# A change to a kernel

A Trainium2 kernel in raw Bass. Each change is traced through the code before it is run; then its result is given, and at the end why.

## The inputs

From the reference program:

~~~python
kernel_name = 'mk_adaln_attn_ffn_d1_seqx_r4_2ea6de'
~~~

The reference program's inputs, by name, type and shape:

~~~text
x: float32 [8, 256, 1024]
itok_B_0_23: int32 [8]
itok_B_3_7: int32 [8]
L0_cond_W: float32 [1024, 1024]
L0_cond_b: float32 [1024]
L0_cond_lora_As: float32 [32, 1024, 16]
L0_cond_lora_Bs: float32 [32, 16, 1024]
L0_attn_w_q: float32 [1024, 1024]
L0_attn_w_k: float32 [1024, 256]
L0_attn_w_v: float32 [1024, 256]
L0_attn_w_o: float32 [1024, 1024]
L0_cond2_weight: float32 [8, 1024, 1024]
L0_ffn_router_w: float32 [4, 1024]
L0_ffn_A: float32 [4, 16, 1024]
L0_ffn_B: float32 [4, 1024, 16]
~~~

## The kernel

This version passes the check below. Parts that the changes do not touch are left out, as marked.

~~~python
from contextlib import ExitStack
import numpy as np
import concourse.bass as bass
from concourse import mybir
P = 128
B, T, D = 8, 256, 1024
KT = D // P
H, G, HD = 32, 8, 32
HG = H // G
NKV = G * HD
NQKV = D + 2 * NKV
R = 16
LORA_SCALE = 2.0
E = 4
ER = E * R
EC = ER + E
FFN_SCALE = 4.0
T2 = 2 * T
PAIRS = B // 2
# ... lines 20 to 26 left out
BLOCKS = ["k0", "q0", "q1", "q2", "v0", "v1", "q3", "k1", "q4", "q5", "q6", "q7"]
NB = len(BLOCKS)
CHUNKS = 3
CB = NB // CHUNKS
# ... lines 31 to 33 left out
def f(ap):
    return ap.bitcast(F32)
# ... lines 36 to 39 left out
R1 = R0 + 32768
R2 = R1 + 22528
# ... lines 42 to 44 left out
    def at(name, shape, dt, offset):
        return nc.alloc_sbuf_tensor_at(name, shape, dt, offset=offset)
    return at
def fold_stage(nc, sem, at, ctx, wq, id_sb, idx_sb, ones, W, Wqkv, bias, lora_BT, ident, idx, idx2_sb, idx2,
               b_scratch, bb_scratch):
    st = Stage()
    w_hi, w_lo = at("w_hi", [P, KT, D], F32R, R0), at("w_lo", [P, KT, D], F32R, R1)
    w_raw = at("w_raw", [P, KT, D], F32, R1)
    q_hi, q_lo = at("q_hi", [P, KT, 512], F32R, R1 + 32768), at("q_lo", [P, KT, 512], F32R, R1 + 49152)
    q_raw = at("q_raw", [P, KT, 512], F32, R1 + 49152)
    bt_hi, bt_lo = at("bt_hi", [P, KT, B, R], F32R, R1 + 65536), at("bt_lo", [P, KT, B, R], F32R, R1 + 69632)
    bt_raw = at("bt_raw", [P, B, KT, R], F32, R1 + 73728)
    bp = at("bp", [P, 2, 512], F32R, R1 + 73728)
    acc = at("acc", [P, 512], F32, R1 + 77824)
    brow = at("brow", [2, 512], F32R, R1 + 77824)
# ... lines 60 to 63 left out
    q_landed = [sem(f"q_landed{k}") for k in range(KT)]
# ... lines 65 to 73 left out
    st.w_used, st.tile_done, st.id_landed, st.idx_landed = w_used, tile_done, id_landed, idx_landed
    st.b_used, st.bias_done, st.bp_stored, st.brow_stored = b_used, bias_done, bp_stored, brow_stored
    st.tile_lo, st.bp_done, st.brow_done, st.ones_set = tile_lo, bp_done, brow_done, ones_set
    def by_batch(ap):
        return ap.rearrange("p k b r -> p b k r")
    def bank(j, m):
        return (m + 2 * j) % 8
    def sync(sp, ahead):
        def load_q(j, k):
            sp.dma_start(q_raw[:, k], Wqkv[k * P:(k + 1) * P, j * 512:(j + 1) * 512]).then_inc(q_landed[k], 16)
# ... lines 84 to 92 left out
        for j in range(CHUNKS):
# ... lines 94 to 102 left out
            for part in range(2):
                sp.dma_start(b_scratch[part, :, cols], f(bp[:, part])).then_inc(bp_stored, 16)
            sp.wait_ge(brow_done, j + 1)
            sp.dma_start(bb_scratch[:, cols], f(brow[:])).then_inc(brow_stored, 16)
    def gpsimd(pool):
        pool.memset(ones[:], 1.0).then_inc(ones_set, 1)
        pool.wait_ge(idx_landed, 32)
        for b in range(B):
            slot = pool.value_load(idx_sb[0:1, b:b + 1], min_val=0, max_val=31)
            pool.dma_start(bt_raw[:, b], lora_BT[bass.ds(slot, 1)].rearrange("s p k r -> p (s k) r")
                           ).then_inc(bt_landed, 16)
    def scalar(act, ahead):
        def split_q(j, k):
            act.wait_ge(q_landed[k], 16 * (j + 1))
            nc.scalar.activation(q_hi[:, k], q_raw[:, k], ACT.Copy).then_inc(q_hi_done, 1)
        for k in range(KT):
            split_q(0, k)
            act.wait_ge(w_landed[k], 16)
            nc.scalar.activation(w_hi[:, k], w_raw[:, k], ACT.Copy).then_inc(w_hi_done, 1)
        act.wait_ge(bt_landed, 16 * B)
        nc.scalar.activation(by_batch(bt_hi[:]), bt_raw[:], ACT.Copy).then_inc(bt_hi_done, 1)
        for j in range(CHUNKS):
            if j == CHUNKS - 1:
                ahead(act, False)
            for m in range(KT):
                act.wait_ge(tile_done, KT * j + m + 1)
                nc.scalar.activation(wq[:, CB * j:CB * (j + 1), 0, m * P:(m + 1) * P],
                                     psF[:, bank(j, m)].rearrange("p (u c) -> p u c", u=CB),
                                     ACT.Copy).then_inc(tile_hi, 1)
# ... lines 132 to 139 left out
            nc.scalar.activation(bp[:, 0], psF[:, bank(j, 0)], ACT.Copy).then_inc(bp_hi_done, 1)
            act.wait_ge(bias_done, j + 1)
            nc.scalar.activation(brow[:], psF[0:2, bank(j, 1)], ACT.Copy).then_inc(brow_hi_done, 1)
    def vector(dve, ahead):
        def split_q(j, k):
            dve.wait_ge(q_hi_done, KT * j + k + 1)
            dve.tensor_tensor(q_lo[:, k], q_raw[:, k], f(q_hi[:, k]), ALU.subtract).then_inc(q_lo_done, 1)
        def accumulate(j):
# ... lines 148 to 151 left out
            for k in range(KT):
                dve.wait_ge(q_lo_done, KT * j + k + 1)
                for part, q in enumerate((q_hi, q_lo)):
                    n = 2 * (KT * j + k) + part
                    if k == 0 and part == 0:
# ... lines 157 to 161 left out
        for k in range(KT):
            split_q(0, k)
            dve.wait_ge(w_hi_done, k + 1)
            dve.tensor_tensor(w_lo[:, k], w_raw[:, k], f(w_hi[:, k]), ALU.subtract).then_inc(w_lo_done, 1)
        dve.wait_ge(bt_hi_done, 1)
        dve.tensor_tensor(by_batch(bt_lo[:]), bt_raw[:], by_batch(f(bt_hi[:])), ALU.subtract).then_inc(bt_lo_done, 1)
        dve.wait_ge(id_landed, 16)
        for j in range(CHUNKS):
# ... lines 170 to 172 left out
            for m in range(KT):
                dve.wait_ge(tile_hi, KT * j + m + 1)
                units, cols = slice(CB * j, CB * (j + 1)), slice(m * P, (m + 1) * P)
                dve.tensor_tensor(wq[:, units, 1, cols], psF[:, bank(j, m)].rearrange("p (u c) -> p u c", u=CB),
                                  f(wq[:, units, 0, cols]), ALU.subtract).then_inc(tile_lo, 1)
# ... lines 178 to 183 left out
            dve.tensor_tensor(bp[:, 1], psF[:, bank(j, 0)], f(bp[:, 0]), ALU.subtract).then_inc(bp_done, 1)
            dve.wait_ge(brow_hi_done, j + 1)
            dve.scalar_tensor_tensor(brow[:], f(brow[:]), id_sb[0:2, 1:2], psF[0:2, bank(j, 1)],
                                     ALU.mult, ALU.subtract).then_inc(brow_done, 1)
    def tensor(pe):
        def first_row_tile():
            for i, (w, q) in enumerate(((w_hi, q_hi), (w_hi, q_lo), (w_lo, q_hi))):
# ... lines 191 to 193 left out
                elif i == 1:
# ... lines 195 to 197 left out
                for m in range(KT):
                    pe.matmul(psF[:, bank(0, m)], w[:, 0, m * P:(m + 1) * P], q[:, 0], start=(i == 0), stop=False)
        for j in range(CHUNKS):
            for k in range(KT):
# ... lines 202 to 207 left out
                for m in range(KT):
                    if j and k == 0:
                        if m < 6:
                            pe.wait_ge(tile_lo, KT * (j - 1) + m + 3)
                        elif m == 6:
# ... lines 213 to 215 left out
                    for i, (w, q) in enumerate(((w_hi, q_hi), (w_hi, q_lo), (w_lo, q_hi))):
                        mm = pe.matmul(psF[:, bank(j, m)], w[:, k, m * P:(m + 1) * P], q[:, k],
# ... lines 218 to 225 left out
            for k in range(KT):
                for i, (b, q) in enumerate(((bt_hi, q_hi), (bt_hi, q_lo), (bt_lo, q_hi))):
                    mm = pe.matmul(psF[:, bank(j, 0)], b[:, k].rearrange("p b r -> p (b r)"), q[:, k],
# ... lines 229 to 234 left out
            pe.matmul(psF[0:2, bank(j, 1)], ones[:, 0:2], acc[:], start=True, stop=True).then_inc(bias_done, 1)
    st.sync, st.gpsimd, st.scalar, st.vector, st.tensor = sync, gpsimd, scalar, vector, tensor
    return st
WORK = [
    ([], ["q2:0-4"]),
    (["v0"], ["q2:4-8"]),
# ... lines 241 to 262 stand in the diff
def work(n, part):
    for w in FIRST.get(n, WORK[n % STEPS])[part] if n < N else []:
        p = n // STEPS + (w[0] == "+")
        u, _, ks = w.lstrip("+").partition(":")
        first, end = (int(v) for v in ks.split("-")) if ks else (0, KT)
        if p < PAIRS:
# ... lines 269 to 292 stand in the diff
    u_stack = at("u_stack", [98, T2], F32R, R1 + 14336)
    b_stack = at("b_stack", [98, NQKV], F32R, R1 + 16384)
    k_stack = at("k_stack", [98, 2, G, T], F32R, R2)
    q_stack = at("q_stack", [98, QS, 2, HG, T], F32R, R2 + 16384)
    probs = at("probs", [P, KK, HG * T], F32, R2 + 40960)
    v_sb = at("v_sb", [P, 2, KK, G, HD], F32, R2 + 49152)
    nmax_rows = at("nmax_rows", [16, 2, P], F32, R2 + 53248)
    o_sb = at("o_sb", [P, 2, T], F32, R2 + 54272)
    rden = at("rden", [P, T], F32, R2 + 56320)
    psP = ctx.enter_context(nc.psum_tensor("psP", [P, 2, 512], F32))
    psS = ctx.enter_context(nc.psum_tensor("psS", [P, 2, 512], F32))
    psT = ctx.enter_context(nc.psum_tensor("psT", [P, 2, 512], F32))
# ... lines 305 to 318 stand in the diff
    rows_landed = [sem(f"rows_landed{i}") for i in range(2)]
    st_done, exp_done = sem("st_done"), sem("exp_done")
    sum_done, pv_done, rden_done, o_copied = sem("sum_done"), sem("pv_done"), sem("rden_done"), sem("o_copied")
    o_stored = [sem(f"o_stored{i}") for i in range(2)]
    st.proj_done, st.proj_act, st.proj_dve, st.s_max = proj_done, proj_act, proj_dve, s_max
# ... lines 324 to 329 stand in the diff
    def bank(p, u):
        return unit(p, u) % 2
    def load_x(sp, p, k):
        if p:
            sp.wait_ge(x_used, KT * (p - 1) + k + 1)
        elif k < KT - 1:
            sp.wait_ge(before.w_used, k + 1)
        else:
            sp.wait_ge(before.tile_done, CHUNKS * KT)
        sp.dma_start(both(x_raw[:, k, 1]), xT[2 * p:2 * p + 2, :, k].rearrange("b p t -> p b t")).then_inc(x_landed[k], 16)
# ... lines 340 to 348 stand in the diff
            act.wait_ge(filled, 1)
        for c in range(2):
            ins = nc.scalar.activation(a_stack[:, c, :, c * R:(c + 1) * R], a_raw[:, c], ACT.Copy)
        ins.then_inc(a_hi_done, 1)
    def split_a_lo(dve, p):
        dve.wait_ge(a_hi_done, p + 1)
        for c in range(2):
            ins = dve.tensor_tensor(a_stack[:, c, :, (2 + c) * R:(3 + c) * R], a_raw[:, c],
                                    f(a_stack[:, c, :, c * R:(c + 1) * R]), ALU.subtract)
        ins.then_inc(a_lo_done, 1)
# ... lines 359 to 366 left out
    def ahead_vector(dve, last):
        for k in [KT - 1] if last else range(KT - 1):
            split_x_lo(dve, 0, k)
        if not last:
            split_a_lo(dve, 0)
    def sync(sp):
        def load_b(p):
            if p:
                sp.wait_ge(proj_done, unit(p, "u"))
# ... lines 376 to 391 stand in the diff
            if 1 <= n <= N:
                _, _, c, slot = where(n - 1)
                sp.wait_ge(rows_done, n)
# ... lines 395 to 419 stand in the diff
        def load_a(p):
            for c in range(2):
                slot = pool.value_load(idx_sb[0:1, 2 * p + c:2 * p + c + 1], min_val=0, max_val=31)
                pool.dma_start(a_raw[:, c], lora_A[bass.ds(slot, 1)].rearrange("s p k r -> p (s k) r")
                               ).then_inc(a_landed, 16)
        pool.wait_ge(before.w_used, 6)
# ... lines 426 to 430 left out
        pool.wait_ge(before.bias_done, CHUNKS)
        pool.memset(f(k_stack[96:98]), 1.0).then_inc(filled, 1)
        for n in range(N):
            p, s = n // STEPS, n % STEPS
            if s == 2 and p + 1 < PAIRS:
                pool.wait_ge(u_lo_done, p + 1)
                load_a(p + 1)
            for hp in range(2):
                pool.wait_ge(exp_done, TILES * n + 2 * hp + 2)
                if n and hp == 0:
# ... lines 441 to 446 stand in the diff
            act.wait_ge(proj_done, unit(p, "u") + 1)
            nc.scalar.activation(u_t[:], psP[32:64, bank(p, "u")], ACT.Copy).then_inc(proj_act, 1)
            act.wait_ge(proj_dve, dve_unit(p, "u") + 1)
# ... lines 450 to 471 stand in the diff
            if p:
                act.wait_ge(pv_done, STEPS * p + c - 1)
            nc.scalar.activation(v_sb[:, c, t % 2], psP[:, bank(p, f"v{t}"), 0:NKV].rearrange("p (g d) -> p g d", g=G),
                                 ACT.Copy).then_inc(proj_act, 1)
# ... lines 476 to 483 stand in the diff
                act.wait_ge(pv_done, n)
            nc.scalar.activation(probs[:, i % 2, (i // 2) * 512:(i // 2 + 1) * 512], psT[:, i % 2],
                                 ACT.Exp, scale=ATT_SCALE).then_inc(exp_done, 1)
        def step(n):
            p, s = n // STEPS, n % STEPS
            more = n < N and p + 1 < PAIRS
# ... lines 490 to 507 stand in the diff
                exp(n - 2, 2)
# ... lines 509 to 518 stand in the diff
        act.wait_ge(filled, 3)
        for u in ("u", "k0", "q0"):
            evacuate(0, u)
# ... lines 522 to 548 stand in the diff
            dve.tensor_reduce(nmax[:, n % 2, 2 * hp:2 * hp + 2, qt], psS[:, i % 2].rearrange("p (h k) -> p h k", h=2),
                              AX.X, ALU.max, negate=True).then_inc(s_max, 1)
        def split_maxima(n):
            flat = nmax[:, n % 2].rearrange("p h q -> p (h q)")
            dve.wait_ge(s_max, TILES * (n + 1))
            dve.tensor_copy(nmax_parts[:, n % 2, 0:8], flat).then_inc(nmax_hi, 1)
            dve.wait_ge(nmax_hi, n + 1)
            dve.tensor_tensor(nmax_parts[:, n % 2, 8:16], flat, f(nmax_parts[:, n % 2, 0:8]),
                              ALU.subtract).then_inc(nmax_lo, 1)
# ... lines 558 to 561 left out
                dve.wait_ge(o_stored[n % 2], 16 * (n // 2))
            dve.wait_ge(rden_done, n + 1)
            dve.tensor_tensor(o_sb[:, n % 2], psO[:, 0], rden[:], ALU.mult).then_inc(o_copied, 1)
        def step(n):
            p, s = n // STEPS, n % STEPS
            more = n < N and p + 1 < PAIRS
# ... lines 568 to 577 stand in the diff
            if n < N:
# ... lines 579 to 594 stand in the diff
        dve.wait_ge(filled, 3)
        for u in ("u", "k0", "q0"):
            evacuate(0, u)
        for n in range(N + 3):
            step(n)
    def tensor(pe):
        def free(p, u):
            i = unit(p, u) - 2
            if i >= 0:
                pe.wait_ge(proj_act, i + 1)
                q, v = i // NS, SEQ[i % NS]
                if v in SEQ_DVE:
                    pe.wait_ge(proj_dve, dve_unit(q, v) + 1)
            else:
                pe.wait_ge(before.tile_lo, CHUNKS * KT)
        def project_u(p):
            free(p, "u")
            pe.wait_ge(a_lo_done, p + 1)
            out = psP[0:64, bank(p, "u")]
            for c in range(2):
# ... lines 615 to 621 stand in the diff
                              skip_group_check=True)
                    if k:
                        mm = pe.matmul(out[:, cols], a_stack[:, c, k], x[:, k, 0, cols], start=False,
                                       stop=(k == KT - 1))
            mm.then_inc(proj_done, 1)
        def low_rank_ready(p):
# ... lines 628 to 630 left out
        def project(p, u, first, end):
            if first == 0:
                free(p, u)
            i = BLOCKS.index(u)
            out = psP[:, bank(p, u)]
            for k in range(first, end):
                for n_, (w, part) in enumerate(((0, 0), (0, 1), (1, 0))):
                    mm = pe.matmul(out, wq[:, i, w, k * P:(k + 1) * P], x[:, k, part],
                                   start=(k == 0 and n_ == 0), stop=False)
                if u == "q7":
                    mm.then_inc(x_used, 1)
            if end == KT:
                if u == "k0":
                    low_rank_ready(p)
                pe.matmul(out, b_stack[:, i * P:(i + 1) * P], u_stack[:], start=False, stop=True).then_inc(proj_done, 1)
        def project_v(p, t):
            free(p, f"v{t}")
            i = BLOCKS.index("v0")
            out, toks = psP[:, bank(p, f"v{t}"), 0:NKV], slice(t * P, (t + 1) * P)
            for k in range(KT):
                for n_, (w, part) in enumerate(((0, 0), (0, 1), (1, 0))):
                    pe.matmul(out, x[:, k, part, toks], wq[:, i:i + 2, w, k * P:(k + 1) * P],
                              start=(k == 0 and n_ == 0), stop=False)
            pe.matmul(out, u_stack[:, toks], b_stack[:, i * P:(i + 2) * P], start=False, stop=True).then_inc(proj_done, 1)
        def run_work(n, part):
            for p, u, first, end in work(n, part):
                if u == "u":
                    project_u(p)
                elif u[0] == "v":
                    project_v(p, int(u[1]))
                else:
                    project(p, u, first, end)
            ahead.tensor(pe, n, part)
        def scores(n, i):
            p, g, c, slot = where(n)
            hp, qt = i // 2, i % 2
# ... lines 667 to 676 stand in the diff
                mm = pe.matmul(psS[:, i % 2, j * T:(j + 1) * T], q_stack[0:96, slot, c, 2 * hp + j, qt * P:(qt + 1) * P],
                               k_stack[0:96, c, g], start=True, stop=True)
            mm.then_inc(s_done, 1)
        def scores_t(n, i):
            p, g, c, slot = where(n)
            hp, kt = i // 2, i % 2
            if i == 0:
                pe.wait_ge(rows_landed[n % 2], 32 * (n // 2 + 1))
            if n or i >= 2:
                pe.wait_ge(exp_done, TILES * n + i - 1)
            pe.matmul(psT[:, kt], k_stack[0:98, c, g, kt * P:(kt + 1) * P],
                      q_stack[0:98, slot, c, 2 * hp:2 * hp + 2].rearrange("p h t -> p (h t)"),
                      start=True, stop=True).then_inc(st_done, 1)
        def outputs(n):
            p, g, c, _ = where(n)
            pe.wait_ge(exp_done, TILES * (n + 1))
            if n:
                pe.wait_ge(o_copied, n)
            if g == 0:
                pe.wait_ge(proj_act, unit(p, f"v{2 * c + 1}") + 1)
            for kt in range(KK):
                for h in range(HG):
                    pe.matmul(psO[HD * h:HD * h + HD, 0], v_sb[:, c, kt, g], probs[:, kt, h * T:(h + 1) * T],
                              start=(kt == 0), stop=(kt == KK - 1))
            pe.wait_ge(sum_done, 2 * (n + 1))
            for h in range(HG):
# ... lines 703 to 724 left out
            run_work(n, 1)
            if 2 <= n <= N + 1:
                scores_t(n - 2, 2)
                scores_t(n - 2, 3)
        project_u(0)
        project(0, "k0", 0, KT)
# ... lines 731 to 736 stand in the diff
def finish_stage(nc, sem, at, ctx, wq, id_sb, idx_sb, before, ahead, xT, oT, Wo, cond2, RA, ffn_B, outT):
    RAW, SPLIT = 4, 2
    ROWS_AT = [[0], [1], [2], [3], [4], [5], [6, 7], []]
# ... lines 740 to 751 stand in the diff
    ra_raw = at("ra_raw", [P, KT, EC], F32, R0)
    ra_hi, ra_lo = at("ra_hi", [P, KT, EC], F32R, R0 + 2176), at("ra_lo", [P, KT, EC], F32R, R0 + 4352)
    x_sb = at("x_sb", [P, 2, KT, T], F32, R0 + 8192)
    cond_raw, cond_lo = at("cond_raw", [P, RAW, D], F32, R1 + 4096), at("cond_lo", [P, RAW, D], F32R, R1 + 4096)
    cond_hi = at("cond_hi", [P, SPLIT, D], F32R, R0 + 24576)
    g_sb = at("g_sb", [EC, D], F32, R2 + 32768)
# ... lines 758 to 761 left out
    shift, gate, losses = (at(name, [P, 2, E], F32, R2 + 51040 + 32 * i) for i, name in enumerate(("shift", "gate", "losses")))
    top, gsum = (at(name, [P, 2], F32, R2 + 51136 + 32 * i) for i, name in enumerate(("top", "gsum")))
# ... lines 764 to 790 left out
    def o_part(c, part):
        return wq[:, 8 + 2 * c + part].rearrange("p w (k t) -> p (w k) t", t=T)
# ... lines 793 to 796 left out
            sp.wait_ge(wo_done, KT * (n - 1))
        sp.dma_start(o_land(n % 2), oT[n]).then_inc(o_landed[n % 2], 16)
    def load_x(sp, n):
        sp.dma_start(x_sb[:, n % 2], xT[n]).then_inc(x_landed[n % 2], 16)
    def ahead_sync(sp, n):
        s = n - LAST
# ... lines 803 to 814 stand in the diff
        if s == 13:
            load_x(sp, 1)
            load_o(sp, 1)
    def sync(sp):
        def store(n):
            for j in range(YT):
                sp.wait_ge(y_added, YT * n + j + 1)
                sp.dma_start(outT[n, :, 2 * j:2 * j + 2], x_sb[:, n % 2, 2 * j:2 * j + 2]).then_inc(stored, 16)
        sp.wait_ge(before.pv_done, N)
        sp.wait_ge(before.o_copied, N)
        for half in range(2):
            sp.dma_start(fb_raw[ER * half:ER * (half + 1)], ffn_B).then_inc(fb_landed, 16)
        for s in before.o_stored:
# ... lines 828 to 838 left out
    def load_cond(pool, n, ks):
        slot = pool.value_load(idx_sb[0:1, n:n + 1], min_val=0, max_val=7)
        for k in ks:
            if KT * n + k >= RAW:
                pool.wait_ge(cond_used, KT * n + k - RAW + 1)
            pool.dma_start(cond_raw[:, k % RAW], cond2[bass.ds(slot, 1), k].rearrange("s p d -> (s p) d")
# ... lines 845 to 848 left out
    def scale_hi(act, n):
        act.wait_ge(o_landed[n % 2], 16 * (n // 2 + 1))
        nc.scalar.activation(o_part(n % 2, 0), o_land(n % 2), ACT.Copy).then_inc(o_hi_done, 1)
    def scale_lo(dve, n):
        dve.wait_ge(o_hi_done, n + 1)
        dve.tensor_tensor(o_part(n % 2, 1), o_land(n % 2), f(o_part(n % 2, 0)), ALU.subtract).then_inc(o_lo_done, 1)
# ... lines 855 to 860 left out
    def w_o_tile(pe, n, m, ks):
        out = psW[:, m % 2, 0:T]
        if ks[0] == 0:
            if n == 0 and m < 2:
                pe.wait_ge(wo_lo_done, KT)
                pe.wait_ge(o_lo_done, 1)
                pe.wait_ge(before.proj_act, PAIRS * NS)
                pe.wait_ge(before.proj_dve, PAIRS * ND)
            else:
                pe.wait_ge(x2_done, KT * n + m - 1)
        for k in ks:
            for i, (w, o) in enumerate(((0, 0), (0, 1), (1, 0))):
# ... lines 873 to 876 left out
    def cond_row_hi(act, r):
# ... lines 878 to 880 left out
        nc.scalar.activation(cond_hi[:, r % SPLIT], cond_raw[:, r % RAW], ACT.Copy).then_inc(cond_hi_done, 1)
    def cond_row_lo(dve, r):
        dve.wait_ge(cond_hi_done, r + 1)
        dve.tensor_tensor(cond_lo[:, r % RAW], cond_raw[:, r % RAW], f(cond_hi[:, r % SPLIT]),
                          ALU.subtract).then_inc(cond_lo_done, 1)
    def cond_row(pe, n, k):
        r = KT * n + k
        pe.wait_ge(cond_lo_done, r + 1)
        if k == 0:
            if n == 0:
                pe.wait_ge(ra_lo_done, 1)
                pe.wait_ge(before.s_max, 4 * N)
            else:
                pe.wait_ge(g_copied, n)
        for i, (a, w) in enumerate(((ra_hi, cond_hi[:, r % SPLIT]), (ra_hi, cond_lo[:, r % RAW]),
                                    (ra_lo, cond_hi[:, r % SPLIT]))):
            for half in range(2):
                mm = pe.matmul(psG[0:EC, half], a[:, k], w[:, half * 512:(half + 1) * 512],
                               start=(k == 0 and i == 0), stop=(k == KT - 1 and i == 2))
        mm.then_inc(cond_used, 1)
    def ahead_scalar(act, n):
        s = n - LAST
        if s in WO_SPLIT:
# ... lines 904 to 910 stand in the diff
            nc.scalar.activation(ra_hi[:], ra_raw[:], ACT.Copy).then_inc(ra_hi_done, 1)
        for r in ROWS_SPLIT.get(s, ()):
# ... lines 913 to 919 stand in the diff
            residual(dve, 0, m)
        if part == 1 and s == 14:
            dve.wait_ge(ra_hi_done, 1)
            dve.tensor_tensor(ra_lo[:], ra_raw[:], f(ra_hi[:]), ALU.subtract).then_inc(ra_lo_done, 1)
        if part == 1:
            for r in ROWS_SPLIT.get(s, ()):
                cond_row_lo(dve, r)
    def ahead_gpsimd(pool, n):
        s = n - LAST
        if s in WO_SPLIT:
            k = WO_SPLIT[s]
# ... lines 931 to 937 stand in the diff
        if m is not None:
            w_o_tile(pe, 0, m, range(KT))
        k = ROWS_MULT.get((n - LAST, part))
        if k is not None:
            cond_row(pe, 0, k)
    def scalar(act):
# ... lines 944 to 948 left out
        def gated_part(n):
            act.wait_ge(gated_turned, n)
            nc.scalar.activation(gated_hi[:], psX[:, 1, 0:T], ACT.Copy, scale=FFN_SCALE).then_inc(gated_hi_done, 1)
        def batch(n):
            if n:
                gates(n)
# ... lines 955 to 961 stand in the diff
            if n == 0:
                act.wait_ge(fb_landed, 32)
                nc.scalar.activation(fb_stack[:], fb_raw[:], ACT.Copy).then_inc(fb_hi_done, 1)
            act.wait_ge(cond_used, KT * (n + 1))
            nc.scalar.activation(g_sb[:], psG[0:EC].rearrange("p a b -> p (a b)"), ACT.Copy).then_inc(g_copied, 1)
            if n + 1 < B:
                cond_row(KT * (n + 1))
                cond_row(KT * (n + 1) + 1)
        act.wait_ge(before.pv_done, N)
        act.wait_ge(before.o_copied, N)
# ... lines 972 to 975 left out
    def vector(dve):
        def cond_row(r):
            cond_row_lo(dve, r)
        def gates(n):
            done = [0]
            def step(ins):
                done[0] += 1
                ins.then_inc(chain, 1)
# ... lines 984 to 990 left out
            dve.tensor_tensor(shift[:], logit, wide(top[:]), ALU.subtract).then_inc(shifted, 1)
            for i in range(E - 1):
                ins = dve.tensor_tensor(beats[:, :, i], logit[:, :, i:i + 1].to_broadcast([P, 2, E]), logit, ALU.is_ge)
            step(ins)
# ... lines 995 to 997 left out
            step(dve.tensor_tensor(losses[:, :, 0:E - 1], losses[:, :, 0:E - 1], wins[:], ALU.subtract))
# ... lines 999 to 1004 left out
            for t in range(2):
                for copy in range(2):
                    ins = dve.tensor_tensor(gated[:, t, copy * ER:(copy + 1) * ER].rearrange("p (e r) -> p e r", e=E),
# ... lines 1008 to 1010 left out
            ins.then_inc(gated_done, 1)
        def gated_part(n):
            dve.wait_ge(gated_hi_done, n)
            dve.scalar_tensor_tensor(gated_lo[:], psX[:, 1, 0:T], FFN_SCALE, f(gated_hi[:]),
                                     ALU.mult, ALU.subtract).then_inc(gated_lo_done, 1)
# ... lines 1016 to 1023 left out
            dve.tensor_tensor(x_sb[:, c, 2 * j:2 * j + 2], x_sb[:, c, 2 * j:2 * j + 2],
                              psY[:, j % 2].rearrange("p (m t) -> p m t", m=2), ALU.add).then_inc(y_added, 1)
        def batch(n):
            if n:
                gates(n)
            for m in range(KT):
                if m == 7 and n:
# ... lines 1031 to 1037 stand in the diff
                if n == 0:
                    if m == 1:
                        for e in range(E):
                            ins = dve.memset(chosen[:, e:e + 1], e - 1.5)
                        for i in range(E - 1):
                            dve.memset(later[:, i, 0:i + 1], 0.0)
                            ins = dve.memset(later[:, i, i + 1:E], 1.0)
                        ins.then_inc(chain, 1)
# ... lines 1046 to 1053 left out
                if m == 6 and n == 0:
                    dve.wait_ge(fb_hi_done, 1)
                    dve.tensor_tensor(fb_stack[ER:P], fb_raw[ER:P], f(fb_stack[ER:P]),
                                      ALU.subtract).then_inc(fb_lo_done, 1)
# ... lines 1058 to 1066 left out
    def tensor(pe):
        def turn_g(n):
            if n == 0:
                pe.wait_ge(before.o_copied, N)
# ... lines 1071 to 1091 left out
        def y_tile(n, j):
            if j == 0:
                pe.wait_ge(gated_lo_done, n)
                if n == 1:
                    pe.wait_ge(fb_lo_done, 1)
            if j >= 2 or n > 1:
                pe.wait_ge(y_added, YT * (n - 1) + j - 1)
            for m in (2 * j, 2 * j + 1):
                for i, g in enumerate((gated_hi, gated_lo)):
                    mm = pe.matmul(psY[:, j % 2, (m % 2) * T:(m % 2 + 1) * T], fb_stack[:, m * P:(m + 1) * P], g[:],
# ... lines 1102 to 1108 stand in the diff
            turn_g(0)
            middle(0)
        def batch(n):
            pe.wait_ge(o_lo_done, n + 1)
            for m in range(KT):
                if m == 7:
# ... lines 1115 to 1117 left out
                elif n > 1 or m:
# ... lines 1119 to 1135 left out
    st.sync, st.gpsimd, st.scalar, st.vector, st.tensor = sync, gpsimd, scalar, vector, tensor
    return st
_INS = ["xT", "itok_A", "itok_C", "W", "bias", "lora_A", "lora_BT", "Wqkv", "Wo", "cond2", "RA", "ffn_B", "ident"]
def build(nc, a, outT):
    oT = nc.dram_tensor("o_scratch", (B, P, G, T), F32).ap()
    b_scratch = nc.dram_tensor("b_scratch", (2, P, NQKV), F32).ap()
    bb_scratch = nc.dram_tensor("bb_scratch", (2, NQKV), F32).ap()
    with ExitStack() as outer:
        def sem(name):
            return outer.enter_context(nc.semaphore(name))
        at = placer(nc)
# ... lines 1147 to 1150 left out
        nmax = at("nmax", [P, 2, HG, 2], F32, SMALL + 736)
        nmax_parts = at("nmax_parts", [P, 2, 2 * HG * 2], F32R, SMALL + 800)
# ... lines 1153 to 1188 left out
def kernel(x, itok_B_0_23, itok_B_3_7, L0_cond_W, L0_cond_b, L0_cond_lora_As, L0_cond_lora_Bs, L0_attn_w_q,
# ... lines 1190 to 1213 left out
    aps, sent = {}, {}
    for name in _INS:
        v = np.ascontiguousarray(arrays[name])
        sent[f"in_{name}"] = v
        aps[name] = nc.dram_tensor(f"in_{name}", v.shape, mybir.dt.from_np(v.dtype), kind="ExternalInput").ap()
    outT = nc.dram_tensor("outT", (B, P, KT, T), F32, kind="ExternalOutput").ap()
    build(nc, aps, outT)
    r = _run(nc, [sent], core_ids=[0])
    out = r.results[0]["outT"]
    return np.ascontiguousarray(out.transpose(0, 3, 2, 1).reshape(B, T, D))
~~~

## The check

Each version is built for the chip and then run in the instruction-level simulator with its race detector on. The run must end, and the outputs must be finite and agree with the reference within bounds. A version can fail by a data race, a semaphore race, a deadlock, NaN or inf, wrong values, a read of memory that it has not written, or a refusal by the build. The simulator fills memory that was never written with NaN and refuses most reads of bytes that still belong to an earlier tile.

## Change 1, to the kernel above

~~~diff
--- before.py
+++ after.py
@@ -241,22 +241,23 @@
     (["v1"], ["v2"]),
     (["v3"], ["q3:0-4"]),
     (["q3:4-8"], ["k1:0-4"]),
-    (["k1:4-8"], ["q4:0-2"]),
-    (["q4:2-5"], ["q4:5-8"]),
-    (["q5:0-4"], ["q5:4-5"]),
-    (["q5:5-8"], ["q6:0-2"]),
-    (["q6:2-4"], ["q6:4-6"]),
-    (["q6:6-8"], ["q7:0-3"]),
+    (["k1:4-8"], ["q4:0-3"]),
+    (["q4:3-6"], ["q4:6-8", "q5:0-1"]),
+    (["q5:1-4"], ["q5:4-6"]),
+    (["q5:6-8", "q6:0-1"], ["q6:1-4"]),
+    (["q6:4-8"], ["q7:0-3"]),
     (["q7:3-6"], ["q7:6-8"]),
     ([], ["+u"]),
-    (["+k0:0-4"], ["+k0:4-8"]),
-    (["+q0:0-4"], ["+q0:4-8"]),
-    (["+q1:0-4"], ["+q1:4-8"]),
+    (["+k0:0-3"], ["+k0:3-6"]),
+    (["+k0:6-8", "+q0:0-2"], ["+q0:2-5"]),
+    (["+q0:5-8", "+q1:0-1"], ["+q1:1-4"]),
+    (["+q1:4-6"], ["+q1:6-8"]),
 ]
 FIRST = {0: (["q1"], ["v0"]), 1: (["q2:0-4"], ["q2:4-8"])}
 SEQ = ["u", "k0", "q0", "q1", "v0", "q2", "v1", "v2", "v3", "q3", "k1", "q4", "q5", "q6", "q7"]
 NS = len(SEQ)
 SEQ_DVE = [u for u in SEQ if u[0] != "v"]
+SEQ_QK = SEQ_DVE[1:]
 ND = len(SEQ_DVE)
 STEPS = 2 * G
 N = PAIRS * STEPS
@@ -269,24 +270,35 @@
             yield p, u, first, end
 def finished(n, part):
     return [(p, u) for p, u, _, end in work(n, part) if end == KT]
-def evacuated(n, part):
-    units = [(p, u) for p, u in finished(n, part) if u != "q7"]
-    if part == 0 and n:
-        units += [(p, u) for p, u in finished(n - 1, 1) if u == "q7"]
-    return units
 def unit(p, u):
     return NS * p + SEQ.index(u)
 def dve_unit(p, u):
     return ND * p + SEQ_DVE.index(u)
+QS = 3
+COPIES = 3 * HG
+def query_slot(p, g):
+    return (G * p + g) % QS
+def slot_read(p, g):
+    return 2 * (G * p + g - QS) + 1
+def sent(n, part):
+    units = []
+    for m in range(max(n - 2, 0), n + 1):
+        for q in range(2):
+            for p, u in finished(m, q):
+                if u[0] in "qk":
+                    w = slot_read(p, int(u[1:])) + 2 if u[0] == "q" else 0
+                    if (n, part) == max((m, q), (w, 1)) if w > 0 else (n, part) == (m, q):
+                        units.append((p, u))
+    return units
 def attend_stage(nc, sem, at, ctx, wq, id_sb, idx_sb, ones, nmax, nmax_parts, before, ahead, xT, lora_A, b_scratch,
                  bb_scratch, oT):
-    KK = 2
+    KK, XP = 2, 3
     TILES = 4
-    QS = 3
     st = Stage()
     x = at("x_hl", [P, KT, 2, T2], F32R, R0)
     x_raw = at("x_raw", [P, KT, 2, T2], F32, R0)
     p_sum = at("p_sum", [P, HG * T], F32, R1)
+    stage_hi, stage_lo = at("stage_hi", [P, T2], F32R, R1 + 4096), at("stage_lo", [P, T2], F32R, R1 + 6144)
     a_stack = at("a_stack", [P, 2, KT, 4 * R], F32R, R1 + 8192)
     u_t = at("u_t", [32, T2], F32, R1 + 12288)
     a_raw = at("a_raw", [P, 2, KT, R], F32, R1 + 12288)
@@ -305,14 +317,13 @@
     psO = ctx.enter_context(nc.psum_tensor("psO", [P, 2, T], F32))
     psM = ctx.enter_context(nc.psum_tensor("psM", [P, 512], F32))
     x_landed = [sem(f"x_landed{k}") for k in range(KT)]
-    x_hi_done, x_lo_done, x_used = sem("x_hi_done"), sem("x_lo_done"), sem("x_used")
+    x_hi_done, x_lo_done, x_lo_pool, x_used = (sem(v) for v in ("x_hi_done", "x_lo_done", "x_lo_pool", "x_used"))
     a_landed, a_hi_done, a_lo_done = sem("a_landed"), sem("a_hi_done"), sem("a_lo_done")
     filled, b_landed = sem("filled"), sem("b_landed")
     u_hi_done, u_dup_done, u_lo_done = sem("u_hi_done"), sem("u_dup_done"), sem("u_lo_done")
     proj_done, proj_act, proj_dve = sem("proj_done"), sem("proj_act"), sem("proj_dve")
-    half_hi = sem("half_hi")
-    k_dup = [sem(f"k_dup{j}") for j in range(2)]
-    q_dup = [sem(f"q_dup{j}") for j in range(QS)]
+    k_landed = [sem(f"k_landed{j}") for j in range(2)]
+    q_landed = [sem(f"q_landed_{j}") for j in range(QS)]
     s_done, s_max = sem("s_done"), sem("s_max")
     nmax_hi, nmax_lo = sem("nmax_hi"), sem("nmax_lo")
     turned, rows_done = sem("turned"), sem("rows_done")
@@ -324,6 +335,16 @@
     st.exp_done, st.pv_done, st.o_copied, st.o_stored = exp_done, pv_done, o_copied, o_stored
     def both(ap):
         return ap.rearrange("p (b t) -> p b t", b=2)
+    def wait_landed(eng, p, u):
+        j = int(u[1:])
+        if u[0] == "q":
+            eng.wait_ge(q_landed[query_slot(p, j)], 16 * COPIES * ((G * p + j) // QS + 1))
+        else:
+            eng.wait_ge(k_landed[j], 16 * COPIES * (p + 1))
+    def wait_stage(eng, p, u):
+        i = SEQ_QK.index(u)
+        if p or i:
+            wait_landed(eng, p if i else p - 1, SEQ_QK[i - 1])
     def where(n):
         s = n % STEPS
         return n // STEPS, s // 2, s % 2, (n // 2) % QS
@@ -340,9 +361,13 @@
     def split_x_hi(act, p, k):
         act.wait_ge(x_landed[k], 16 * (p + 1))
         nc.scalar.activation(x[:, k, 0], x_raw[:, k, 1], ACT.Copy).then_inc(x_hi_done, 1)
-    def split_x_lo(dve, p, k):
-        dve.wait_ge(x_hi_done, KT * p + k + 1)
-        dve.tensor_tensor(x[:, k, 1], x_raw[:, k, 1], f(x[:, k, 0]), ALU.subtract).then_inc(x_lo_done, 1)
+    def x_lo(p, k):
+        if p == 0:
+            return x_lo_done, k + 1
+        return (x_lo_pool, XP * (p - 1) + k + 1) if k < XP else (x_lo_done, KT + (KT - XP) * (p - 1) + k - XP + 1)
+    def split_x_lo(eng, p, k):
+        eng.wait_ge(x_hi_done, KT * p + k + 1)
+        eng.tensor_tensor(x[:, k, 1], x_raw[:, k, 1], f(x[:, k, 0]), ALU.subtract).then_inc(x_lo(p, k)[0], 1)
     def split_a_hi(act, p):
         act.wait_ge(a_landed, 32 * (p + 1))
         if p == 0:
@@ -376,16 +401,26 @@
             for part, row in ((0, 0), (1, 32), (0, 64)):
                 sp.dma_start(f(b_stack[row:row + 32]), b_scratch[part, 32 * p:32 * p + 32]).then_inc(b_landed, 16)
             sp.dma_start(f(b_stack[96:98]), bb_scratch).then_inc(b_landed, 16)
-        def double(p, u):
-            j = int(u[1:] or 0)
-            if u[0] in "qk":
-                sp.wait_ge(proj_act, unit(p, u) + 1)
+        def send(p, u):
+            j = int(u[1:])
             if u[0] == "q":
-                slot = (G * p + j) % QS
-                sp.dma_start(f(q_stack[64:96, slot]), f(q_stack[0:32, slot])).then_inc(q_dup[slot], 16)
-            elif u[0] == "k":
-                sp.dma_start(f(k_stack[32:64, :, 4 * j:4 * j + 4]),
-                             f(k_stack[0:32, :, 4 * j:4 * j + 4])).then_inc(k_dup[j], 16)
+                slot = query_slot(p, j)
+                if slot_read(p, j) >= 0:
+                    sp.wait_ge(st_done, TILES * (slot_read(p, j) + 1))
+                rows, landed = (0, 64, 32), q_landed[slot]
+            else:
+                if p:
+                    sp.wait_ge(st_done, TILES * (STEPS * (p - 1) + 8 * (j + 1)))
+                rows, landed = (0, 32, 64), k_landed[j]
+            for i, row in enumerate(rows):
+                if i == 0:
+                    sp.wait_ge(proj_act, unit(p, u) + 1)
+                if i == 2:
+                    sp.wait_ge(proj_dve, dve_unit(p, u) + 1)
+                for h in range(HG):
+                    to = q_stack[row:row + 32, slot, :, h] if u[0] == "q" else k_stack[row:row + 32, :, 4 * j + h]
+                    stage = stage_lo if i == 2 else stage_hi
+                    sp.dma_start(f(to), f(both(stage[32 * h:32 * h + 32]))).then_inc(landed, 16)
         def step(n):
             p, s = n // STEPS, n % STEPS
             more = n < N and p + 1 < PAIRS
@@ -395,25 +430,25 @@
                 for part in range(2):
                     sp.dma_start(f(q_stack[96 + part:97 + part, slot, c].rearrange("p h t -> p (h t)")),
                                  nmax_rows[8 * part:8 * part + 8, (n - 1) % 2]).then_inc(rows_landed[(n - 1) % 2], 16)
-            for unit_ in evacuated(n, 0):
-                double(*unit_)
+            for unit_ in sent(n, 0):
+                send(*unit_)
             if n >= 3:
                 po, go, co, _ = where(n - 3)
                 sp.wait_ge(o_copied, n - 2)
                 sp.dma_start(oT[2 * po + co, :, go], o_sb[:, (n - 3) % 2]).then_inc(o_stored[(n - 3) % 2], 16)
             if more:
-                for k in {10: range(0, 3), 11: range(3, KT)}.get(s, ()):
+                for k in {9: range(0, 3), 10: range(3, KT)}.get(s, ()):
                     load_x(sp, p + 1, k)
-            for unit_ in evacuated(n, 1):
-                double(*unit_)
-            if more and s == 12:
+            for unit_ in sent(n, 1):
+                send(*unit_)
+            if more and s == 11:
                 load_b(p + 1)
             ahead.sync(sp, n)
         sp.wait_ge(before.bp_stored, 32 * CHUNKS)
         sp.wait_ge(before.brow_stored, 16 * CHUNKS)
         load_b(0)
         for u in ("k0", "q0"):
-            double(0, u)
+            send(0, u)
         for n in range(N + 3):
             step(n)
     def gpsimd(pool):
@@ -441,6 +476,9 @@
                     pool.wait_ge(pv_done, n)
                 heads = slice(hp * T2, (hp + 1) * T2)
                 pool.tensor_tensor(p_sum[:, heads], probs[:, 0, heads], probs[:, 1, heads], ALU.add).then_inc(sum_done, 1)
+            if (n + 2) % STEPS == 10 and p + 1 < PAIRS:
+                for k in range(XP):
+                    split_x_lo(pool, p + 1, k)
             ahead.gpsimd(pool, n + 2)
     def scalar(act):
         def copy_u(p):
@@ -450,22 +488,10 @@
             nc.scalar.activation(u_stack[0:32], u_t[:], ACT.Copy, scale=LORA_SCALE).then_inc(u_hi_done, 1)
             act.wait_ge(u_hi_done, p + 1)
             nc.scalar.activation(u_stack[32:64], f(u_stack[0:32]), ACT.Copy).then_inc(u_dup_done, 1)
-        def copy_heads(p, u, to):
+        def copy_stage(p, u):
             act.wait_ge(proj_done, unit(p, u) + 1)
-            for h in range(HG):
-                ins = nc.scalar.activation(to(h), both(psP[32 * h:32 * h + 32, bank(p, u)]), ACT.Copy)
-                if h == 1:
-                    ins.then_inc(half_hi, 1)
-            ins.then_inc(proj_act, 1)
-        def copy_k(p, j):
-            if p:
-                act.wait_ge(st_done, TILES * (STEPS * (p - 1) + 8 * (j + 1)))
-            copy_heads(p, f"k{j}", lambda i: k_stack[0:32, :, 4 * j + i])
-        def copy_q(p, g):
-            slot, read_by = (G * p + g) % QS, 2 * (G * p + g - QS) + 1
-            if read_by >= 0:
-                act.wait_ge(st_done, TILES * (read_by + 1))
-            copy_heads(p, f"q{g}", lambda h: q_stack[0:32, slot, :, h])
+            wait_stage(act, p, u)
+            nc.scalar.activation(stage_hi[:], psP[:, bank(p, u)], ACT.Copy).then_inc(proj_act, 1)
         def copy_v(p, t):
             c = t // 2
             act.wait_ge(proj_done, unit(p, f"v{t}") + 1)
@@ -476,8 +502,10 @@
         def evacuate(p, u):
             if u == "u":
                 copy_u(p)
+            elif u[0] == "v":
+                copy_v(p, int(u[1]))
             else:
-                {"k": copy_k, "q": copy_q, "v": copy_v}[u[0]](p, int(u[1]))
+                copy_stage(p, u)
         def exp(n, i):
             act.wait_ge(st_done, TILES * n + i + 1)
             if i == 0 and n:
@@ -490,18 +518,18 @@
             if 1 <= n <= N:
                 act.wait_ge(turned, n)
                 nc.scalar.activation(nmax_rows[:, (n - 1) % 2], psM[0:16, 0:P], ACT.Copy).then_inc(rows_done, 1)
-            if more and s == 12:
+            if more and s == 11:
                 for k in (6, 7):
                     split_x_hi(act, p + 1, k)
             if 2 <= n <= N + 1:
                 exp(n - 2, 0)
                 exp(n - 2, 1)
-            if more and s == 11:
+            if more and s == 10:
                 for k in range(3):
                     split_x_hi(act, p + 1, k)
-            for unit_ in evacuated(n, 0):
+            for unit_ in finished(n, 0):
                 evacuate(*unit_)
-            for unit_ in evacuated(n, 1):
+            for unit_ in finished(n, 1):
                 if unit_[1][0] == "v":
                     evacuate(*unit_)
             if 2 <= n <= N + 1:
@@ -509,10 +537,10 @@
                 exp(n - 2, 3)
             if more and s == 8:
                 split_a_hi(act, p + 1)
-            if more and s == 11:
+            if more and s == 10:
                 for k in range(3, 6):
                     split_x_hi(act, p + 1, k)
-            for unit_ in evacuated(n, 1):
+            for unit_ in finished(n, 1):
                 if unit_[1][0] != "v":
                     evacuate(*unit_)
             ahead.scalar(act, n)
@@ -522,27 +550,16 @@
         for n in range(N + 3):
             step(n)
     def vector(dve):
-        def lows(p, u, to, hi):
-            for h in range(HG):
-                if h == 0:
-                    dve.wait_ge(half_hi, 10 * p + [v for v in SEQ if v[0] in "qk"].index(u) + 1)
-                if h == 2:
-                    dve.wait_ge(proj_act, unit(p, u) + 1)
-                ins = dve.tensor_tensor(to(h), both(psP[32 * h:32 * h + 32, bank(p, u)]), f(hi(h)), ALU.subtract)
-            ins.then_inc(proj_dve, 1)
         def evacuate(p, u):
-            j = int(u[1:] or 0)
             if u == "u":
                 dve.wait_ge(proj_act, unit(p, "u") + 1)
                 dve.tensor_tensor(u_t[:], psP[0:32, bank(p, "u")], u_t[:], ALU.add).then_inc(proj_dve, 1)
                 dve.wait_ge(u_hi_done, p + 1)
                 dve.scalar_tensor_tensor(u_stack[64:96], u_t[:], LORA_SCALE, f(u_stack[0:32]),
                                          ALU.mult, ALU.subtract).then_inc(u_lo_done, 1)
-            elif u[0] == "k":
-                lows(p, u, lambda i: k_stack[64:96, :, 4 * j + i], lambda i: k_stack[0:32, :, 4 * j + i])
-            elif u[0] == "q":
-                slot = (G * p + j) % QS
-                lows(p, u, lambda h: q_stack[32:64, slot, :, h], lambda h: q_stack[0:32, slot, :, h])
+            elif u[0] in "qk":
+                dve.wait_ge(proj_act, unit(p, u) + 1)
+                dve.tensor_tensor(stage_lo[:], psP[:, bank(p, u)], f(stage_hi[:]), ALU.subtract).then_inc(proj_dve, 1)
         def maxima(n, i):
             hp, qt = i // 2, i % 2
             dve.wait_ge(s_done, TILES * n + i + 1)
@@ -568,10 +585,10 @@
             if n < N:
                 maxima(n, 0)
                 maxima(n, 1)
-            if more and s == 12:
-                for k in range(3, KT):
+            if more and s == 11:
+                for k in range(XP, KT):
                     split_x_lo(dve, p + 1, k)
-            for unit_ in evacuated(n - 1, 1) if n else []:
+            for unit_ in finished(n - 1, 1) if n else []:
                 if unit_[1] != "u":
                     evacuate(*unit_)
             ahead.vector(dve, n, 0)
@@ -579,16 +596,13 @@
                 maxima(n, 2)
                 maxima(n, 3)
                 split_maxima(n)
+            for unit_ in finished(n, 0):
+                evacuate(*unit_)
             if n >= 3:
                 normalise(n - 3)
             if more and s == 8:
                 split_a_lo(dve, p + 1)
-            if more and s == 11:
-                for k in range(3):
-                    split_x_lo(dve, p + 1, k)
-            for unit_ in evacuated(n, 0):
-                evacuate(*unit_)
-            for unit_ in evacuated(n, 1):
+            for unit_ in finished(n, 1):
                 if unit_[1] == "u":
                     evacuate(*unit_)
             ahead.vector(dve, n, 1)
@@ -615,7 +629,7 @@
                 cols = slice(c * T, (c + 1) * T)
                 for k in range(KT):
                     if c == 0:
-                        pe.wait_ge(x_lo_done, KT * p + k + 1)
+                        pe.wait_ge(*x_lo(p, k))
                     if k == 0:
                         pe.matmul(out[:, cols], a_stack[:, c, k], x[:, k, 0, cols], start=True, stop=False)
                     pe.matmul(out[0:32, cols], a_stack[:, c, k, 0:32], x[:, k, 1, cols], start=False, stop=False,
@@ -667,10 +681,9 @@
             if i == 0:
                 if n == 0:
                     pe.wait_ge(filled, 3)
-                pe.wait_ge(proj_dve, dve_unit(p, f"q{g}") + 1)
-                pe.wait_ge(q_dup[slot], 16 * ((G * p + g) // QS + 1))
+                wait_landed(pe, p, f"q{g}")
                 if g % 4 == 0:
-                    pe.wait_ge(k_dup[g // 4], 16 * (p + 1))
+                    wait_landed(pe, p, f"k{g // 4}")
             if n or i >= 2:
                 pe.wait_ge(s_max, TILES * n + i - 1)
             for j in range(2):
@@ -731,6 +744,7 @@
         project(0, "q0", 0, KT)
         for n in range(N + 3):
             step(n)
+    st.wait_landed = wait_landed
     st.ahead_sync, st.ahead_scalar, st.ahead_vector = ahead_sync, ahead_scalar, ahead_vector
     st.sync, st.gpsimd, st.scalar, st.vector, st.tensor = sync, gpsimd, scalar, vector, tensor
     return st
@@ -740,12 +754,12 @@
     YT = KT // 2
     CH = 11
     LAST = N - STEPS
-    ROWS_SPLIT = {15: [0, 1], 16: [2], 17: [3, 4], 18: [5]}
-    ROWS_MULT = {(16, 1): 0, (17, 0): 1, (17, 1): 2, (18, 0): 3, (18, 1): 4}
-    WO_LOAD = {2: [0], 3: [1], 4: [2], 5: [3, 4], 6: [5], 7: [6], 8: [7]}
+    ROWS_SPLIT = {15: [0, 1], 16: [2, 3], 17: [4, 5], 18: [6]}
+    ROWS_MULT = {(16 + k // 2, k % 2): k for k in range(6)}
+    WO_LOAD = {2: [0], 3: [1, 2], 4: [3, 4], 5: [5], 6: [6], 7: [7]}
     WO_FREE = ["q1", "q1", "q1", "q2", "v3", "v3", "q3", "k1"]
-    WO_SPLIT = {4 + k: k for k in range(KT)}
-    FIRST_TILES = {(13 + m // 2, m % 2): m for m in range(KT)}
+    WO_SPLIT = {3 + k: k for k in range(KT)}
+    FIRST_TILES = {(12 + m // 2, m % 2): m for m in range(KT)}
     st = Stage()
     wo_raw = at("wo_raw", [P, KT, 2, D], F32, WQ)
     o_raw = at("o_raw", [P, 2, 2, KT, T], F32, WQ + KT * 2 * D * 4)
@@ -803,12 +817,12 @@
         for k in WO_LOAD.get(s, ()):
             sp.wait_ge(before.proj_done, unit(PAIRS - 1, WO_FREE[k]) + 1)
             sp.dma_start(wo_raw[:, k, 1], Wo[k * P:(k + 1) * P]).then_inc(wo_landed[k], 16)
-        if s == 9:
+        if s == 8:
             sp.wait_ge(before.proj_done, unit(PAIRS - 1, "q5") + 1)
             for i in range(2):
                 sp.wait_ge(before.o_stored[i], 16 * G)
             load_o(sp, 0)
-        if s == 12:
+        if s == 11:
             sp.wait_ge(before.proj_done, PAIRS * NS)
             load_x(sp, 0)
             sp.dma_start(ra_raw[:], RA).then_inc(const_landed, 16)
@@ -904,7 +918,7 @@
             k = WO_SPLIT[s]
             act.wait_ge(wo_landed[k], 16)
             nc.scalar.activation(wq[:, k, 0], wo_raw[:, k, 1], ACT.Copy).then_inc(wo_hi_done, 1)
-        if s == 11:
+        if s == 10:
             scale_hi(act, 0)
         if s == 14:
             act.wait_ge(const_landed, 16)
@@ -913,7 +927,7 @@
             cond_row_hi(act, r)
     def ahead_vector(dve, n, part):
         s = n - LAST
-        if part == 1 and s == 12:
+        if part == 1 and s == 10:
             scale_lo(dve, 0)
         m = FIRST_TILES.get((s, 0) if part else (s - 1, 1))
         if m is not None:
@@ -931,7 +945,7 @@
             pool.wait_ge(wo_hi_done, k + 1)
             pool.tensor_tensor(wq[:, k, 1], wo_raw[:, k, 1], f(wq[:, k, 0]), ALU.subtract).then_inc(wo_lo_done, 1)
         if s == 13:
-            pool.wait_ge(before.proj_done, PAIRS * NS)
+            before.wait_landed(pool, PAIRS - 1, "q7")
             load_cond(pool, 0, range(RAW))
     def ahead_tensor(pe, n, part):
         m = FIRST_TILES.get((n - LAST, part))
@@ -955,7 +969,7 @@
                 cond_row(KT * n + 2)
                 cond_row(KT * n + 3)
                 gated_part(n)
-            for k in (4, 5, 6, 7) if n else (6, 7):
+            for k in (4, 5, 6, 7) if n else (7,):
                 cond_row(KT * n + k)
             if n + 1 < B:
                 scale_hi(act, n + 1)
@@ -1031,7 +1045,7 @@
                     turn_copies(n)
                 if n:
                     residual(dve, n, m)
-                if m < 6 and (n or m >= 4):
+                if m < 6 and (n or m >= 5):
                     cond_row(KT * n + m + 2)
                 if m == 7 and n == 0:
                     turn_copies(n)
@@ -1102,7 +1116,7 @@
                                    start=(i == 0), stop=(i == 1))
             mm.then_inc(y_done, 1)
         def first():
-            for k in (5, 6, 7):
+            for k in (6, 7):
                 cond_row(pe, 0, k)
             pe.wait_ge(o_lo_done, 2)
             w_o_tile(pe, 1, 0, range(KT))
~~~

### Trace

1. Hunks in order.
- `WORK`: block boundaries for q4 to q7 and for the next pair's k0, q0, q1 (psP banks).
- `evacuated` goes; `SEQ_QK`, `QS`, `query_slot`, `slot_read`, `sent` arrive.
- New `stage_hi` and `stage_lo` at R1+4096 and R1+6144.
- `half_hi`, `k_dup`, `q_dup` become `x_lo_pool`, `k_landed`, `q_landed`.
- `wait_landed`, `wait_stage`, and `x_lo`; three low splits go to gpsimd.
- sync: `send` issues 12 copies per unit; x loads move to s 9 and 10, b to s 11.
- scalar and vector: one full-width copy and one full-width subtract per q/k unit; vector evacuates part 0 before `normalise`.
- tensor: `scores` waits on landed copies.
- Finish stage: `ROWS_*`, `WO_*` and `FIRST_TILES` move, as do the loads, with row 6 split ahead and row 5 multiplied ahead.

2. Work table. Sixteen entries remain. Every block covers 0-8: q4 is 0-3, 3-6, 6-8; q5 is 0-1, 1-4, 4-6, 6-8; q6 is 0-1, 1-4, 4-8; q7 is 0-3, 3-6, 6-8; k0 is 0-3, 3-6, 6-8; q0 is 0-2, 2-5, 5-8; q1 is 0-1, 1-4, 4-6, 6-8. Finishes (s, part): v0 (1,0), q2 (1,1), v1 (2,0), v2 (2,1), v3 (3,0), q3 (4,0), k1 (5,0), q4 (6,1), q5 (8,0), q6 (9,0), q7 (10,1), +u (11,1), +k0 (13,0), +q0 (14,0), +q1 (15,1). This is the order of `SEQ`, so `proj_done`, `proj_act` and `proj_dve` still count units.

3. Do banks come free in time? q5 starts at (6,1) and needs k1, evacuated in step 5. q6 starts at (8,0) and needs q4, whose DVE part is early in step 7. +k0 at (12,0) needs q7, with DVE in step 11. +q1 at (14,0) needs +k0, evacuated in step 13. `free` holds both readers, so PE cannot write a bank that ACT or DVE reads. DVE reads only after `proj_act`, and ACT's next unit is in the other bank.

4. Staging space. `p_sum` takes 4*256*4 = 4096 bytes and ends at R1+4096. The two stages take 2048 each and end at R1+8192, where `a_stack` starts. The fold's `w_lo` lay there, but the first ACT write waits on `proj_done` for k0, a matmul behind all fold matmuls; matmuls complete in program order, as the Trainium skill's TensorE page says. No overlap.

5. Layout. `both(stage[32h:32h+32])` is [32,2,256]; `q_stack[row:row+32, slot, :, h]` and `k_stack[row:row+32, :, 4j+h]` are the same. Old q rows were hi 0, lo 32, hi 64; the new `(0, 64, 32)` with lo at i = 2 gives the same. Old k rows were hi 0, hi 32, lo 64; `(0, 32, 64)` matches. Partitions come from dim 0 and no partition step sits in a later dim. All 96 rows are written before the first read.

6. Counts. Each send posts 3*4 = 12 copies, 192 in all. q3 uses slot 0 with (3)//3+1 = 2, so 384; the last q7 is query 31, slot 1, waiting for 192*11 = 2112; queries 1, 4, ..., 31 are eleven sends. k waits reach 192*4. Can a later send fill a wait? The next send to a slot waits on `st_done` past its last reader, and that reader waited on the full count. ACT's `wait_stage` precedes the `proj_act` that later sends need. Only full totals are waited on, as the DMA page of the Trainium skill requires when increments arrive separately.

7. Is the stage overwritten early? ACT waits for the previous unit's 192, which include the low copies issued after `proj_dve`. So all DMA reads and DVE's read of `stage_hi` are over. DVE writes `stage_lo` only after the `proj_act` that follows this wait. Closed by `wait_landed(eng, p if i else p - 1, SEQ_QK[i - 1])`, with q7 of the pair before for k0.

8. Does `sent` emit each unit once? w = 2(8p+g)-3. q1 in pair 0 has w = -1 and goes at (0,0). q2 has w = 1, sent (1,1). q3 w = 3, sent (4,0). q4 w = 5, sent (6,1). q5 w = 7, sent (8,0). q6 w = 9, sent (9,1). q7 w = 11, sent (11,1), inside the window n-2. +q0 w = 13, sent (14,0). +q1 w = 15, sent (15,1). Pair 1's q2 has w = 17, sent (17,1). Each appears once, before its first scores: q4 needed at 8, q6 at 12, q7 at 14, +q1 at 18.

9. Deadlock. sync waits for `o_copied` in step n before `sent(n,1)`, while DVE now does `finished(n,0)` before `normalise(n-3)`. A loop would close if a unit finished at (n,0) needed its predecessor sent at (n,1). Part-0 finishes: q3 needs q2 from step 1; k1 needs q3 from (4,0); q5 needs q4 from (6,1); q6 needs q5 from (8,0); +k0 needs q7 from (11,1); +q0 needs +k0 from (13,0). None coincides. In pair 0, q1 needs q0, sent before the loop.

10. The sends in part 1. q4's send waits on DVE in step 7 after maxima(7,0..1); `scores(7)` needs q3, landed earlier. q6 at (9,1) waits for st_done 32, the end of PE step 9, fed by `exp(7,0..1)` ahead of any ACT evacuation. q7 waits for st_done 40 in PE step 11; `project_u` before it needs x splits only. +q1's send waits on DVE step 16, whose maxima need +q0 and +k0, landed from steps 14 and 13. No cycle appears in printed lines; the start of PE `step` is left out.

11. x path. sync step 9 loads k 0-2 after x_used 3, given at (9,1); step 10 loads 3-7 after (10,0) and (10,1). ACT splits 0-5 in step 10, 6 and 7 at the start of 11. gpsimd splits 0-2 at its n = 8, where `p + 1` is right. DVE splits 3-7 in step 11, before +u at (11,1). Values: pair 1 k = 3 gives `x_lo_done` 8+0+1 = 9; pair 2 k = 0 gives `x_lo_pool` 4. They agree with five and three increments a pair. The gpsimd operands are all SBUF, so the engine may take them. PE waits on both semaphores in the c = 0 loop.

12. `load_b` at s 11 waits for q7's projection and precedes +k0 at (13,0). `copy_u` overwrites `u_stack` after `proj_done` of +u, past q7. Closed.

13. Wo. Loads for k = 3 and 4 at s 4 wait on q2 and v3; 6 waits on q3, 7 on k1. Splits run at s 3 to 10, each after its load. `load_o(0)` at s 8 waits on q5, done (8,0), and covers only the q5 block. DVE's `scale_lo` at the end of s 10 follows ACT's `scale_hi` at s 10; ACT's q7 copy before it needs q6, sent at (9,1). `FIRST_TILES` at s 12 finds wo_lo 8, o_lo 1 and all evacuations; `load_x` for the residual is at s 11.

14. Is `cond_raw` (R1+4096 to R1+20480) loaded over live staging? gpsimd now waits for the last q7 to land. That implies its `proj_act`, `proj_dve` and `proj_done`, and by the stage chain all earlier reads; `u_stack` and `b_stack` are finished too. The send needs st(57), in step s 11, ahead of this wait.

15. Condition rows. Split ahead: 0 to 6; then ACT `(7,)` and DVE m = 5 give row 7. Multiplied ahead: 0 to 5; `first` does 6 and 7. Row 6's split at s 18 would need row 4 multiplied, which is at (18,0), its low part from s 17. Row 0 at (16,0) needs s_max 4N, from s 15. Rows 4 to 6 need gpsimd loads whose loop is left out; `load_cond`'s ring wait for row 6 is cond_used 3, met at (17,0).

16. No fault was found. The riskiest access is ACT's write of the single `stage_hi` while twelve copies may be reading it; `wait_stage(act, p, u)` closes it, and step 9 shows that this wait meets no cycle. Remaining doubt lies in the omitted PE step order and gpsimd tail. The forecast is a pass.

Verdict before the run: it passes the check (chance of passing: 87 in 100).

### Result

The version passed the check. It also gave the right result on a Trainium2 chip.

## Why change 1 passed

A near version failed with a semaphore race:

~~~text
SemaphoreRace: DVE (I-4202) increments semaphore 149:x_lo_done from 11 to 12 and is not ordered after PE (I-7432)'s wait for it >= 9, which can be met by Pool (I-1529) (incremented it to 9) and also by this update: on hardware the wait may pass after either.
~~~

From that version to this one:

~~~diff
--- before.py
+++ after.py
@@ -293,5 +293,5 @@
 def attend_stage(nc, sem, at, ctx, wq, id_sb, idx_sb, ones, nmax, nmax_parts, before, ahead, xT, lora_A, b_scratch,
                  bb_scratch, oT):
-    KK = 2
+    KK, XP = 2, 3
     TILES = 4
     st = Stage()
@@ -318,5 +318,5 @@
     psM = ctx.enter_context(nc.psum_tensor("psM", [P, 512], F32))
     x_landed = [sem(f"x_landed{k}") for k in range(KT)]
-    x_hi_done, x_lo_done, x_used = sem("x_hi_done"), sem("x_lo_done"), sem("x_used")
+    x_hi_done, x_lo_done, x_lo_pool, x_used = (sem(v) for v in ("x_hi_done", "x_lo_done", "x_lo_pool", "x_used"))
     a_landed, a_hi_done, a_lo_done = sem("a_landed"), sem("a_hi_done"), sem("a_lo_done")
     filled, b_landed = sem("filled"), sem("b_landed")
@@ -362,7 +362,11 @@
         act.wait_ge(x_landed[k], 16 * (p + 1))
         nc.scalar.activation(x[:, k, 0], x_raw[:, k, 1], ACT.Copy).then_inc(x_hi_done, 1)
-    def split_x_lo(dve, p, k):
-        dve.wait_ge(x_hi_done, KT * p + k + 1)
-        dve.tensor_tensor(x[:, k, 1], x_raw[:, k, 1], f(x[:, k, 0]), ALU.subtract).then_inc(x_lo_done, 1)
+    def x_lo(p, k):
+        if p == 0:
+            return x_lo_done, k + 1
+        return (x_lo_pool, XP * (p - 1) + k + 1) if k < XP else (x_lo_done, KT + (KT - XP) * (p - 1) + k - XP + 1)
+    def split_x_lo(eng, p, k):
+        eng.wait_ge(x_hi_done, KT * p + k + 1)
+        eng.tensor_tensor(x[:, k, 1], x_raw[:, k, 1], f(x[:, k, 0]), ALU.subtract).then_inc(x_lo(p, k)[0], 1)
     def split_a_hi(act, p):
         act.wait_ge(a_landed, 32 * (p + 1))
@@ -474,5 +478,5 @@
                 pool.tensor_tensor(p_sum[:, heads], probs[:, 0, heads], probs[:, 1, heads], ALU.add).then_inc(sum_done, 1)
             if (n + 2) % STEPS == 10 and p + 1 < PAIRS:
-                for k in range(3):
+                for k in range(XP):
                     split_x_lo(pool, p + 1, k)
             ahead.gpsimd(pool, n + 2)
@@ -583,5 +587,5 @@
                 maxima(n, 1)
             if more and s == 11:
-                for k in range(3, KT):
+                for k in range(XP, KT):
                     split_x_lo(dve, p + 1, k)
             for unit_ in finished(n - 1, 1) if n else []:
@@ -626,5 +630,5 @@
                 for k in range(KT):
                     if c == 0:
-                        pe.wait_ge(x_lo_done, KT * p + k + 1)
+                        pe.wait_ge(*x_lo(p, k))
                     if k == 0:
                         pe.matmul(out[:, cols], a_stack[:, c, k], x[:, k, 0, cols], start=True, stop=False)
~~~

The easiest place to break was the split of the low x parts between two engines. For `p + 1` gpsimd writes k = 0 to 2 in `for k in range(XP)`, and DVE writes k = 3 to 7. Nothing orders DVE's subtracts after gpsimd's: each waits only on `x_hi_done`.

The near version counted both on `x_lo_done`, and PE waited with `KT * p + k + 1`. For pair 1, k = 0, that is 9. The message shows Pool raising the count to 9, a DVE update from 11 to 12 that may come earlier, and PE's wait for >= 9. A DVE increment could open that wait while `x[:, 0, 1]` still lacked its new low part.

The passing code gives each writer its own count: `return (x_lo_pool, XP * (p - 1) + k + 1) if k < XP else (x_lo_done, KT + (KT - XP) * (p - 1) + k - XP + 1)`. The producer takes the semaphore from `x_lo(p, k)[0]` and PE waits with `pe.wait_ge(*x_lo(p, k))`. Pair 1 waits for 1, 2, 3 on the pool count and 9 to 13 on DVE's. The next pair's increments follow `x_used`, behind these PE waits.

The deciding rule, that a wait must not be meetable by another unordered increment, comes from the message.

The trace in hindsight. The forecast was right. Step 11 decided it: two semaphores, with 9 for pair 1 k = 3 and 4 for pair 2 k = 0, both recounted as correct. It checked the counts but did not ask whether one engine's increments could stand in for the other's, which is the near version's fault.

Step 16 is false in "twelve copies may be reading it": eight copies of a send read `stage_hi`, and the four with i = 2 read `stage_lo`. The wait it names covers all twelve.

Step 10 is false in "needs x splits only": `project_u` also waits in `free(p, "u")` for q6's evacuation and then on `a_lo_done`. Both come from earlier steps (9 and 8), so its conclusion stands.

Steps 10, 15 and 16 leaned on left-out lines: the start of PE's `step`, the gpsimd tail and the rest of `cond_row_hi`. The result settles these doubts for the simulator run; the chip run also gave the right result.

To carry over. When part of a loop's producers moves to a second engine, check whether the consumer's wait on a shared count can be met by either engine's increments. If nothing orders the two engines, give each its own semaphore and recount the thresholds for each round.
